# A change to a kernel

A Trainium2 kernel in Tile. Each change is traced through the code before it is run; then its result is given, and at the end why.

## The reference

~~~python
import numpy as np
import jax
import jax.numpy as jnp
def _softmax(x, axis=-1):
    return jax.nn.softmax(x, axis=axis)
def _gelu(x):
    return jax.nn.gelu(x, approximate=True)
def _silu(x):
    return jax.nn.silu(x)
def _sigmoid(x):
    return jax.nn.sigmoid(x)
def _layernorm(x, axis=-1, eps=1e-5):
    m = jnp.mean(x, axis=axis, keepdims=True)
    v = jnp.var(x, axis=axis, keepdims=True)
    return (x - m) / jnp.sqrt(v + eps)
def _scatter_add(tgt, idx, src, axis=0):
    return tgt.at[idx].add(src)
def _segment_sum(src, seg, n):
    return jax.ops.segment_sum(src, seg, n)
kernel_name = 'mk_adj_resnorm_d2_adj_512_ea45e1'
def setup_inputs(seed: int = 0):
    np.random.seed(seed)
    _w = jnp.asarray
    def _rec_inputs():
        import jax
        import jax.numpy as jnp
        _gk = jax.random.key(seed)
        x = -0.0005207 + 1.001 * jax.random.normal(jax.random.fold_in(_gk, 1), (3327, 512), jnp.float32)
        _a = jax.random.bernoulli(jax.random.fold_in(_gk, 2), 0.00120228, (3327, 3327))
        _a = jnp.logical_or(_a, jnp.swapaxes(_a, -1, -2))
        _a = jnp.logical_or(_a, jnp.eye(3327, dtype=bool))
        _af = _a.astype(jnp.float32)
        adj = _af
        return x, adj
    x, adj = _rec_inputs()
    def _L0_gnn_setup():
        import jax, jax.numpy as jnp
        import numpy as np
        N, F, H, FO = (4096, 512, 4, 128)
        NEG_INF = -10000000000.0
        LRELU_ALPHA = 0.2
        key = jax.random.key(seed)
        k_x, k_a, k_w, k_as, k_an = jax.random.split(key, 5)
        X = jax.random.normal(k_x, (N, F), dtype=jnp.float32)
        A = (jax.random.uniform(k_a, (N, N)) < 0.01).astype(jnp.float32)
        A = jnp.minimum(A + jnp.eye(N, dtype=jnp.float32), 1.0)
        W = jax.random.normal(k_w, (H, F, FO), dtype=jnp.float32) * 0.05
        b = jnp.zeros((H, FO), dtype=jnp.float32)
        a_self = jax.random.normal(k_as, (H, FO), dtype=jnp.float32) * 0.05
        a_neigh = jax.random.normal(k_an, (H, FO), dtype=jnp.float32) * 0.05
        return {'X': X, 'A': A, 'W': W, 'b': b, 'a_self': a_self, 'a_neigh': a_neigh}
    _L0_gnn_all = _L0_gnn_setup()
    _L0_gnn_in = {k: v for k, v in _L0_gnn_all.items() if k in ('W', 'b', 'a_self', 'a_neigh', )}
    del _L0_gnn_all
    def _L1_gnn_setup():
        import jax, jax.numpy as jnp
        import numpy as np
        N = 6144
        D_IN = 512
        D_OUT = 512
        DENSITY = 0.005
        key = jax.random.key(seed)
        ks = jax.random.split(key, 12)
        x = jax.random.normal(ks[0], (N, D_IN), dtype=jnp.float32)
        adj_a = (jax.random.uniform(ks[1], (N, N)) < DENSITY).astype(jnp.float32)
        adj_b = (jax.random.uniform(ks[2], (N, N)) < DENSITY).astype(jnp.float32)
        W_sa = jax.random.normal(ks[3], (D_IN, D_OUT), dtype=jnp.float32) * (1.414 / np.sqrt(D_IN + D_OUT))
        a_sa = jax.random.normal(ks[4], (1, 2 * D_OUT), dtype=jnp.float32) * (1.414 / np.sqrt(1 + 2 * D_OUT))
        stdv = 1.0 / np.sqrt(D_OUT)
        W_gcnb = jax.random.uniform(ks[5], (D_IN, D_OUT), minval=-stdv, maxval=stdv, dtype=jnp.float32)
        b_gcnb = jax.random.uniform(ks[6], (D_OUT,), minval=-stdv, maxval=stdv, dtype=jnp.float32)
        s = 1.0 / np.sqrt(2 * D_IN)
        Wa = jax.random.uniform(ks[7], (1, 2 * D_IN), minval=-s, maxval=s, dtype=jnp.float32)
        ba = jax.random.uniform(ks[8], (1,), minval=-s, maxval=s, dtype=jnp.float32)
        Wb = jax.random.uniform(ks[9], (1, 2 * D_IN), minval=-s, maxval=s, dtype=jnp.float32)
        bb = jax.random.uniform(ks[10], (1,), minval=-s, maxval=s, dtype=jnp.float32)
        return {'x': x, 'adj_a': adj_a, 'adj_b': adj_b, 'W_sa': W_sa, 'a_sa': a_sa, 'W_gcnb': W_gcnb, 'b_gcnb': b_gcnb, 'Wa': Wa, 'ba': ba, 'Wb': Wb, 'bb': bb}
    _L1_gnn_all = _L1_gnn_setup()
    _L1_gnn_in = {k: v for k, v in _L1_gnn_all.items() if k in ('W_sa', 'a_sa', 'W_gcnb', 'b_gcnb', 'Wa', 'ba', 'Wb', 'bb', )}
    del _L1_gnn_all
    return {
        "x": x,
        "adj": adj,
        "L0_gnn_W": _L0_gnn_in["W"],
        "L0_gnn_b": _L0_gnn_in["b"],
        "L0_gnn_a_self": _L0_gnn_in["a_self"],
        "L0_gnn_a_neigh": _L0_gnn_in["a_neigh"],
        "L1_gnn_W_sa": _L1_gnn_in["W_sa"],
        "L1_gnn_a_sa": _L1_gnn_in["a_sa"],
        "L1_gnn_W_gcnb": _L1_gnn_in["W_gcnb"],
        "L1_gnn_b_gcnb": _L1_gnn_in["b_gcnb"],
        "L1_gnn_Wa": _L1_gnn_in["Wa"],
        "L1_gnn_ba": _L1_gnn_in["ba"],
        "L1_gnn_Wb": _L1_gnn_in["Wb"],
        "L1_gnn_bb": _L1_gnn_in["bb"],
    }
def reference(x, adj, L0_gnn_W, L0_gnn_b, L0_gnn_a_self, L0_gnn_a_neigh, L1_gnn_W_sa, L1_gnn_a_sa, L1_gnn_W_gcnb, L1_gnn_b_gcnb, L1_gnn_Wa, L1_gnn_ba, L1_gnn_Wb, L1_gnn_bb):
    import jax
    import jax.numpy as jnp
    def _L0_gnn_ref(X, A, W, b, a_self, a_neigh):
        import jax, jax.numpy as jnp
        import numpy as np
        N, F, H, FO = (4096, 512, 4, 128)
        NEG_INF = -10000000000.0
        LRELU_ALPHA = 0.2
        feats = jnp.einsum('nf,hfo->hno', X, W)
        e_s = jnp.einsum('hno,ho->hn', feats, a_self)
        e_n = jnp.einsum('hno,ho->hn', feats, a_neigh)
        logits = e_s[:, :, None] + e_n[:, None, :]
        logits = jnp.where(logits > 0, logits, LRELU_ALPHA * logits)
        logits = logits + NEG_INF * (1.0 - A)[None, :, :]
        attn = jax.nn.softmax(logits, axis=-1)
        out = jnp.einsum('hnm,hmo->hno', attn, feats)
        out = out + b[:, None, :]
        out = jnp.transpose(out, (1, 0, 2)).reshape(X.shape[0], -1)
        return jax.nn.relu(out)
    def _L1_gnn_ref(x, adj_a, adj_b, W_sa, a_sa, W_gcnb, b_gcnb, Wa, ba, Wb, bb):
        import jax, jax.numpy as jnp
        import numpy as np
        N = 6144
        D_IN = 512
        D_OUT = 512
        DENSITY = 0.005
        type_sum_a = adj_a @ x
        type_sum_b = adj_b @ x
        attn_a = jax.nn.sigmoid(jnp.concatenate([type_sum_a, x], axis=1) @ Wa.T + ba)
        attn_b = jax.nn.sigmoid(jnp.concatenate([type_sum_b, x], axis=1) @ Wb.T + bb)
        h = x @ W_sa
        Hd = h.shape[1]
        s_left = h @ a_sa[0, :Hd]
        s_right = h @ a_sa[0, Hd:]
        scores = s_left[:, None] + s_right[None, :]
        e = jnp.where(adj_a != 0, jnp.exp(-jax.nn.leaky_relu(scores, 0.01)), 0.0)
        attn = e / (jnp.sum(e, axis=1, keepdims=True) + 1e-05)
        x_a = attn @ h
        x_b = adj_b @ (x @ W_gcnb) + b_gcnb
        return jax.nn.sigmoid(attn_a * x_a + attn_b * x_b)
    x = _layernorm(x + _L0_gnn_ref(x, adj, L0_gnn_W, L0_gnn_b, L0_gnn_a_self, L0_gnn_a_neigh), axis=-1)
    x = _layernorm(x + _L1_gnn_ref(x, adj, adj, L1_gnn_W_sa, L1_gnn_a_sa, L1_gnn_W_gcnb, L1_gnn_b_gcnb, L1_gnn_Wa, L1_gnn_ba, L1_gnn_Wb, L1_gnn_bb), axis=-1)
    return x
~~~

## The kernel

This version passes the check below. Parts that the changes do not touch are left out, as marked.

~~~python
from contextlib import ExitStack
import concourse.bass as bass
import concourse.tile as tile
from concourse import mybir
from concourse.masks import make_identity
from concourse._compat import with_exitstack
F32 = mybir.dt.float32
AF = mybir.ActivationFunctionType
ALU = mybir.AluOpType
AX = mybir.AxisListType
PSUM = bass.MemoryType.PSUM
P = 128
LN_EPS = 1e-5
I32 = mybir.dt.int32
BF16 = mybir.dt.bfloat16
BIG = 1e30
# ... lines 17 to 23 stand in the diff
U = 6
GB = 7
AT = 12
NCOL = 8
GRP = 4
CH = 512
def halves_of(nt):
    return [
        [m0 + 4 * c + s for s in range(4) for c in range(4) if m0 + 4 * c + s < m1] for m0, m1 in ((0, 16), (16, nt))
    ]
def pairs_of(nt):
    ms = sum(halves_of(nt), [])
    return list(zip(ms[::2], ms[1::2]))
def row_bcast(src, n, offset=0):
    return bass.AP(tensor=src.tensor, offset=src.offset + offset, ap=[[0, P], [1, n]])
# ... lines 39 to 44 left out
def top8(nc, pool, dst, src, width, tag, i):
    for r in range(S // 8):
        nc.vector.max(dst[:, 8 * r : 8 * r + 8], src)
        if 8 * (r + 1) < S:
            rest = pool.tile([P, width], F32, tag=f"top{tag}", name=f"top{tag}{i}_{r}", bufs=2)
            nc.vector.match_replace(rest, dst[:, 8 * r : 8 * r + 8], src, 0.0)
            src = rest
@with_exitstack
def sparse_pass(
    ctx: ExitStack,
    tc: tile.TileContext,
    flag: bass.AP,
    x: bass.AP,
    xB: bass.AP,
# ... lines 59 to 64 stand in the diff
    a_neigh: bass.AP,
    W_sa: bass.AP,
    a_sa: bass.AP,
    W_g: bass.AP,
    b_g: bass.AP,
    Wa: bass.AP,
    ba: bass.AP,
    Wb: bass.AP,
    bb: bass.AP,
    out: bass.AP,
):
    nc = tc.nc
    N, F = out.shape
    NP = x.shape[0]
    H, FO = a_self.shape
    KT = F // P
    NT = NP // P
    assert len(CAPS) == NT == sum(NG) and NP == N + 1
    HC = F // 2 + H
    ROW = F + 2 * H
    chunks = list(range(0, NP, CH))
    T0 = (0, NG[0])
# ... lines 87 to 94 stand in the diff
            out=dst, out_offset=bass.IndirectOffsetOnAxis(ap=rows, axis=0), in_=src, in_offset=None,
            bounds_check=last, oob_is_err=last is None,
        ).ins
        tc.declare_no_dep(put, group=group, reason="their rows are disjoint")
        tc.add_to_no_dep_group(group, put)
        nc.gpsimd.nop(nofuse=True)
    x1a = ctx.enter_context(tc.tile_pool(name="x1a", bufs=1))
    x1 = [x1a.tile([P, NG[0], ROW], F32, name="x1a"), None]
    srt = [const.tile([P, n, LW], I32, name=f"srt{i}") for i, n in enumerate(NG)]
    ident = const.tile([P, P], F32, name="ident")
    ones = const.tile([P, P], F32, name="ones")
# ... lines 106 to 121 stand in the diff
    p0 = tc.alloc_tile_pool(name="p0", bufs=1, side="right")
    psl = tc.alloc_tile_pool(name="psl", bufs=1, space=PSUM, side="right")
    pj = tc.alloc_tile_pool(name="pj", bufs=1, side="left")
    psf = tc.alloc_tile_pool(name="psf", bufs=2, space=PSUM, side="left")
    w0 = pj.tile([P, KT, 2, HC], F32, name="w0")
    nc.sync.dma_start(w0, W0)
    a_rows = []
    for s, a in enumerate((a_neigh, a_self)):
        a_row = pj.tile([P, F], F32, name=f"a_row{s}")
        nc.scalar.dma_start(a_row, row_bcast(a, F))
        a_rows.append(a_row)
    xcs = {}
    def load_x(i):
        if i < len(chunks):
            cw = min(CH, NP - chunks[i])
            xc = xcs[i] = pj.tile([P, KT, CH], F32, tag="xc", name=f"xc{i}", bufs=3)
            nc.sync.dma_start(xc[:, :, :cw], xB[i] if cw == CH else xL)
    halves = halves_of(NT)
    loaded = {}
    def load_adj(i):
        cw = min(CH, NP - chunks[i])
        for q, (a, b) in enumerate(pairs_of(NT)):
            at = p0.tile([P, 2, CH], F32, tag="at", name=f"at{i}_{a}", bufs=AT)
            nc.sync.dma_start(at[:, :, :cw], adjB[i, q] if cw == CH else adjL[q])
# ... lines 146 to 151 left out
    for s in range(2):
        a_row = pj.tile([P, F], F32, name=f"asa_row{s}")
        nc.scalar.dma_start(a_row, row_bcast(a_sa, F, s * F))
        asa_rows.append(a_row)
    load_x(1)
# ... lines 157 to 162 stand in the diff
    nc.gpsimd.memset(pow2, 0.0)
    pq = p0.tile([P, 8], I32, name="pq")
    nc.gpsimd.iota(pq, pattern=[[-16, 8]], base=0, channel_multiplier=1)
    inside = p0.tile([P, 8], F32, name="inside")
    nc.vector.tensor_scalar(inside, pq, 0, None, ALU.is_ge)
    upto = p0.tile([P, 8], F32, name="upto")
    nc.vector.tensor_scalar(upto, pq, 15, None, ALU.is_le)
    nc.vector.tensor_mul(inside, inside, upto)
    nc.vector.tensor_scalar(inside, inside, 256.0, None, ALU.mult)
    nc.vector.tensor_scalar(pq, pq, 127, None, ALU.add)
# ... lines 173 to 178 stand in the diff
    )
    NM = max(NG)
    degs = p0.tile([P, ND, NM], F32, name="degs")
    nc.gpsimd.iota(
        degs, pattern=[[-1, ND], [0, NM]], base=ND - 1, channel_multiplier=0,
        allow_small_or_imprecise_dtypes=True,
    )
    before = p0.tile([P, P], F32, name="before")
    nc.gpsimd.memset(before, 1.0)
    nc.gpsimd.affine_select(
        before, before, pattern=[[1, P]], compare_op=ALU.is_gt, fill=0.0, base=0, channel_multiplier=-1
    )
    all1 = p0.tile([P, ND * NM], F32, name="all1")
# ... lines 192 to 198 stand in the diff
            (nc.vector, nc.gpsimd)[s].tensor_mul(
                prod,
                w0[:, :, hh, 0 : 2 * FO].rearrange("p k (h o) -> p k h o", h=2),
                a_rows[s][:, hh * 2 * FO : (hh + 1) * 2 * FO]
                .rearrange("p (k h o) -> p k h o", k=1, h=2)
                .to_broadcast([P, KT, 2, FO]),
            )
            nc.vector.tensor_reduce(w0[:, :, s, 2 * FO + 2 * hh : 2 * FO + 2 * hh + 2], prod, AX.X, ALU.add)
# ... lines 207 to 219 stand in the diff
            for s in range(2):
                src = w[0:1, s * F : (s + 1) * F].rearrange("o (k p) -> p (o k)", p=P)
# ... lines 222 to 227 stand in the diff
    for s in range(2):
        for k in range(KT):
# ... lines 230 to 235 stand in the diff
        xc = xcs[i]
        o = t * P - chunks[i]
        pf = psf.tile([P, 2, 512], F32, tag="pf", name=f"pf{t}")
        for k, hh in ((k, hh) for hh in range(2) for k in range(KT)):
            nc.tensor.matmul(
                pf[:, hh, :HC], xc[:, k, o : o + P], w0[:, k, hh, :], start=(k == 0), stop=(k == KT - 1)
            )
# ... lines 243 to 259 stand in the diff
            for m in ms:
                c, s = (m - 16 * half) // 4, (m - 16 * half) % 4
                nc.tensor.matmul(
# ... lines 263 to 268 stand in the diff
            )
    def turn_codes(i):
        for j in range(span(i)[1]):
            if j % 2 == 0:
                two = psl.tile([P, 2, 2 * P], F32, tag="pv", name=f"pv{i}_{j}", bufs=2)
            pv = pvs[i, j] = two[:, j % 2, :]
            for half, w in enumerate(widths):
                nc.tensor.transpose(
                    pv[:, half * P : half * P + w], vs[i][:w, half, j * P : (j + 1) * P], ident[:w, :w]
                )
    def top_codes(i):
        ent = ents[i] = p0.tile([P, 4, S], F32, tag="ent", name=f"ent{i}", bufs=2)
        for j in range(span(i)[1]):
            top8(nc, p0, ent[:, j, :], pvs[i, j][:, : P + widths[1]], P + widths[1], "v", f"{i}_{j}")
    def decode(i):
        _, nt, _, _ = span(i)
        ent = ents[i]
        bn = p0.tile([P, 4, S], I32, tag="bn", name=f"bn{i}")
        nc.vector.tensor_copy(bn[:, :nt], ent[:, :nt])
        nc.vector.tensor_scalar(bn[:, :nt], bn[:, :nt], 255, None, ALU.bitwise_and)
        code = codes_left[i] = p0.tile([P, 4, S], F32, tag="code", name=f"code{i}")
        nc.vector.tensor_sub(code[:, :nt], ent[:, :nt], bn[:, :nt])
        cand = cands[i] = p0.tile([P, 4, LEVELS, S], F32, tag="cand", name=f"cand{i}")
        bit = p0.tile([P, 4, S], F32, tag="bit", name=f"bit{i}")
        for lv in range(LEVELS):
            nc.vector.tensor_scalar(
                bit[:, :nt].bitcast(I32), code[:, :nt].bitcast(I32), 0x7F800000, None, ALU.bitwise_and
            )
            nc.vector.tensor_add(cand[:, :nt, lv, :], bit[:, :nt], bn[:, :nt])
            nc.vector.tensor_sub(code[:, :nt], code[:, :nt], bit[:, :nt])
    def pick(i):
        t0, nt, g, l0 = span(i)
        nc.vector.tensor_reduce(ovf[:, t0 : t0 + nt, 0], codes_left[i][:, :nt], AX.X, ALU.max)
        nc.vector.tensor_scalar(ovf[:, t0 : t0 + nt, 1], ents[i][:, :nt, S - 1], -255.0, None, ALU.add)
        key = p0.tile([P, 4, S], F32, tag="key", name=f"key{i}")
        for j in range(nt):
            top8(nc, p0, key[:, j, :], cands[i][:, j].rearrange("p l s -> p (l s)"), LEVELS * S, "c", t0 + j)
        nc.vector.tensor_scalar(ovf[:, t0 : t0 + nt, 2], key[:, :nt, S - 1], -255.0, None, ALU.add)
        some = p0.tile([P, 4, S], F32, tag="some", name=f"some{i}")
        nc.vector.tensor_scalar(some[:, :nt], key[:, :nt], 255.5, None, ALU.is_gt)
        nc.vector.tensor_reduce(deg[g][:, l0 : l0 + nt], some[:, :nt], AX.X, ALU.add)
        low = p0.tile([P, 4, S], I32, tag="low", name=f"low{i}")
        nc.vector.tensor_copy(low[:, :nt], key[:, :nt])
        nc.vector.tensor_scalar(low[:, :nt], low[:, :nt], 255, 4, ALU.bitwise_and, ALU.logical_shift_left)
        nc.vector.tensor_scalar(
            key[:, :nt].bitcast(I32), key[:, :nt].bitcast(I32), 23, None, ALU.logical_shift_right
        )
        nc.vector.tensor_add(low[:, :nt], low[:, :nt], key[:, :nt].bitcast(I32))
# ... lines 317 to 323 stand in the diff
        oh = p0.tile([P, ND * NM], F32, tag="oh", name=f"oh{g}")[:, : ND * n]
        nc.vector.tensor_tensor(
            oh.rearrange("p (v t) -> p v t", v=ND), degs[:, :, :n],
            deg[g].rearrange("p (o t) -> p o t", o=1).to_broadcast([P, ND, n]), ALU.is_equal,
        )
        hot[g] = oh
    def rank_b(g):
        n = NG[g]
# ... lines 332 to 337 left out
        tots = p0.tile([P, ND * NM], F32, tag="tots", name=f"tots{g}")[:, :w]
        nc.vector.tensor_copy(tots, tot[:, :w])
        cum = p0.tile([P, ND * NM], F32, tag="cum", name=f"cum{g}")[:, :w]
        nc.vector.tensor_tensor_scan(cum, all1[:, :w], tots, 0.0, ALU.mult, ALU.add)
# ... lines 342 to 344 left out
        rk = p0.tile([P, NM], F32, tag="rk", name=f"rk{g}")
        nc.vector.tensor_reduce(rk[:, :n], cum.rearrange("p (v t) -> p t v", v=ND), AX.X, ALU.add)
        ranki = p0.tile([P, NM], I32, tag="ranki", name=f"ranki{g}", bufs=2)
# ... lines 348 to 354 left out
    def sort(g, ranki, queue):
        put = lambda t: scatter(f"lists{g}", lists[g][:, :], ranki[:, t : t + 1], st[:, T0[g] + t, :])
        tasks.extend(lambda t=t: put(t) for t in range(NG[g]))
        tasks.append(lambda: queue.dma_start(srt[g], lists[g].rearrange("(t p) w -> p t w", p=P)))
        if g == 0:
            tasks.extend(lambda j=j: own_x(j) for j in range(NG[0]))
    def own_x(j):
        nc.gpsimd.indirect_dma_start(
            out=row1(j)[:, 0:F], out_offset=None, in_=x, in_offset=bass.IndirectOffsetOnAxis(ap=own(j), axis=0)
# ... lines 364 to 381 stand in the diff
            t = next(ts, None)
            if t is not None:
                features(t)
                later(3)
    NC0 = NG[0] * P // CH
    assert NG[0] * P % CH == 0
    more(3)
    rankis = [None, None]
    for i in range(len(chunks)):
# ... lines 391 to 397 left out
        decode(i)
        pick(i)
        if i == NC0 - 1:
            rank_a(0)
        more(4)
    later(len(tasks))
    rank_a(1)
    rankis[1] = rank_b(1)
    psf.release()
    pj.release()
    gp = ctx.enter_context(tc.tile_pool(name="gp", bufs=1))
# ... lines 409 to 427 stand in the diff
        nc.vector.bn_stats(st6, y)
        nc.vector.bn_aggr(mv, st6)
    def rsqrt(pool, mv, n, tag):
# ... lines 431 to 436 left out
        nc.vector.tensor_scalar(r.bitcast(I32), t.bitcast(I32), -1.0, float(0x5F3759DF), ALU.mult, ALU.add)
        for _ in range(3):
            nc.vector.tensor_mul(t, r, r)
            nc.vector.scalar_tensor_tensor(t, t, -0.5, v, ALU.mult, ALU.mult)
            nc.vector.scalar_tensor_tensor(r, t, 1.5, r, ALU.add, ALU.mult)
        nc.vector.scalar_tensor_tensor(d, mv[:, :n, 0], -1.0, r, ALU.mult, ALU.mult)
        return r, d
    class Norm:
# ... lines 445 to 447 left out
        def add(self, k, y):
            if self.mv is None:
# ... lines 450 to 455 left out
            self.first, self.mv = k + 1, None
            return done
    first = list(range(NG[0]))
# ... lines 459 to 477 stand in the diff
        nc.vector.tensor_mul(w[:, :c], w[:, :c], den.to_broadcast([P, c, H]))
    def attend(j):
# ... lines 480 to 488 stand in the diff
                else:
# ... lines 490 to 496 stand in the diff
        for k in range(KT):
            nc.tensor.transpose(pt[:, k, :], row1(j)[:, k * P : (k + 1) * P], ident)
    def columns2(j):
        xt1 = m0.tile([P, KT, P], F32, tag="xt1", name=f"xt1_{j}")
        nc.scalar.copy(xt1, turned[j])
        pcol = psx.tile([P, NCOL], F32, tag="pcol", name=f"pcol{j}", bufs=2)
        for k in range(KT):
            nc.tensor.matmul(pcol, xt1[:, k, :], v1[:, k, :], start=(k == 0), stop=(k == KT - 1))
        turned[j] = pcol
    def columns3(j):
        nc.vector.tensor_copy(row1(j)[:, F : F + NCOL], turned[j])
    def publish(j, scale, shift):
        row = row1(j)[:, 0:F]
        nc.scalar.activation(row, row, AF.Identity, scale=scale, bias=shift)
        col = row1(j)[:, F : F + NCOL]
# ... lines 512 to 518 stand in the diff
    sort(1, rankis[1], nc.sync)
    later(len(tasks))
    psl.release()
# ... lines 522 to 527 stand in the diff
        nc.tensor.matmul(psum, ones, v1[:, k, :], start=(k == 0), stop=(k == KT - 1))
    nc.vector.tensor_copy(v1sum, psum)
    norm = Norm(m0, "n0", {3, 7, 11, 15, 19, 22, 23, 24, 25})
    weigh_a(order0[0])
    weigh_b(order0[0])
    ready = [[], []]
# ... lines 534 to 541 stand in the diff
        ready = [ready[1], []]
        if 2 <= i < NT + 2:
            columns2(order0[i - 2])
        if i < NT:
            attend(order0[i])
# ... lines 547 to 553 stand in the diff
                k0, scale, shift = done
                ready[1] = [
                    (order0[k], scale[:, k - k0 : k - k0 + 1], shift[:, k - k0 : k - k0 + 1]) for k in range(k0, i)
# ... lines 557 to 565 left out
    m1 = ctx.enter_context(tc.tile_pool(name="m1", bufs=2))
# ... lines 567 to 571 left out
    by_len = sorted(range(NT), key=lambda j: CAPS[j])
# ... lines 573 to 576 left out
    while short or long:
        order += long[:1] + short[:1]
        short, long = short[1:], long[1:]
# ... lines 580 to 593 stand in the diff
        nc.vector.tensor_add(gate[:, 0:2], gate[:, 4:6], row1(j)[:, F + 4 : F + 6])
        for i in range(1, len(got[j])):
# ... lines 596 to 610 stand in the diff
                    left -= 1
# ... lines 612 to 634 stand in the diff
                elif s0 + i not in two:
                    single.append(g[:, i, 0:F])
        if not sums_of_two:
            plain[j] = ps.tile([P, F], F32, tag="acc", name=f"acc1_{j}", bufs=2)
# ... lines 639 to 645 stand in the diff
        src = sums[j] if half == 0 else zs[j, "sp"]
        pt = (ps, ps1)[half].tile([P, KT, P], F32, tag="pt", name=f"pt{half}_{j}")
        for k in range(KT):
            nc.tensor.transpose(pt[:, k, :], src[:, k * P : (k + 1) * P], ident)
        sT = zs[j, half] = m1.tile([P, KT, P], F32, tag=f"sT{half}", name=f"sT{half}_{j}")
        nc.scalar.copy(sT, pt)
# ... lines 652 to 658 left out
    norm = Norm(m1, "n1", ends)
    at_ = lambda i: order[i] if 0 <= i < NT else None
    for i in range(3):
        got[at_(i)] = gather(table1, at_(i))
# ... lines 663 to 666 left out
    for i in range(NT + 3):
        j, j1, jp, jpp = at_(i), at_(i + 1), at_(i - 1), at_(i - 2)
        if at_(i + 3) is not None:
            got[at_(i + 3)] = gather(table1, at_(i + 3))
        if jp is not None:
            sp = zs[jp, "sp"] = m1.tile([P, F], F32, tag="sp", name=f"sp{jp}")
            nc.scalar.activation(sp, plain[jp], AF.Copy, scale=gates[jp][:, 1:2])
            turn(jp, 0)
            turn(jp, 1)
        if j is not None:
            plain_sum(j, False)
            weighted(j, 0)
        if jpp is not None:
            za = zs[jpp] = m1.tile([P, F], F32, tag="za", name=f"za{jpp}", bufs=GRP + 3)
            nc.vector.scalar_tensor_tensor(za, bias_g, gates[jpp][:, 1:2], proj[jpp], ALU.mult, ALU.add)
            nc.scalar.activation(za, za, AF.Tanh, scale=0.5)
        if jp is not None:
            project(jp, 0)
        if j is not None:
            plain_sum(j, True)
            weighted(j, 1)
        if jp is not None:
# ... lines 689 to 691 left out
        if ready:
            k0, scale, shift = ready
# ... lines 694 to 729 left out
):
    nc = tc.nc
    N, F = x.shape
    H, _, FO = W0.shape
    KT = F // P
    NT = (N + P - 1) // P
# ... lines 736 to 750 left out
    const = ctx.enter_context(tc.tile_pool(name="const", bufs=1))
    ident = const.tile([P, P], F32, name="ident")
# ... lines 753 to 774 left out
    def normalise(pool, t0, tiles, stats):
        nt = len(tiles)
# ... lines 777 to 791 left out
    with tc.tile_pool(name="feats", bufs=1) as feats_pool:
        feats = feats_pool.tile([P, NT, F], F32, name="feats")
        with tc.tile_pool(name="p0", bufs=1) as p0, tc.tile_pool(name="p0s", bufs=2) as p0s, tc.tile_pool(
            name="p0ps", bufs=2, space=PSUM
        ) as ps0:
# ... lines 797 to 809 left out
            for c0 in range(0, N, CH):
# ... lines 811 to 813 left out
                for t in range(c0 // P, (c0 + cw + P - 1) // P):
                    r, o = rows(t), t * P - c0
                    pe = ps0.tile([P, 2 * H], F32, tag="pe", name=f"pe{t}")
                    pf = ps0.tile([P, F], F32, tag="pf", name=f"pf{t}")
# ... lines 818 to 832 left out
            MC = (N + NC3 - 1) // NC3
            for t in range(NT):
                r = rows(t)
                for c in range(NC3):
                    m0, mw = c * MC, min(MC, N - c * MC)
# ... lines 838 to 846 left out
            es = ecol[:, :, 0:H]
# ... lines 848 to 855 left out
        NB, G = 512, 4
        with tc.tile_pool(name="m0", bufs=2) as m0p, tc.tile_pool(name="m0o", bufs=1, space=PSUM) as pso, tc.tile_pool(
# ... lines 858 to 930 left out
    hg = ctx.enter_context(tc.tile_pool(name="hg", bufs=1))
    hf = hg.tile([P, NT, F], F32, name="hf")
    gf = hg.tile([P, NT, F], F32, name="gf")
    NCOL = 6
    pc = hg.tile([P, NT, NCOL], F32, name="pc")
# ... lines 936 to 938 left out
    with tc.tile_pool(name="p1", bufs=1) as p1, tc.tile_pool(name="p1s", bufs=2) as p1s, tc.tile_pool(
        name="p1ps", bufs=2, space=PSUM
    ) as ps1:
# ... lines 942 to 945 left out
        v1 = p1.tile([P, KT, NCOL], F32, name="v1")
# ... lines 947 to 981 left out
    NB = NJ * P
    with tc.tile_pool(name="m1", bufs=2) as m1p, tc.tile_pool(name="m1o", bufs=1, space=PSUM) as pso, tc.tile_pool(
        name="m1t", bufs=2, space=PSUM
    ) as pst:
        for n0 in range(0, N, NB):
# ... lines 987 to 995 left out
            acc = m1p.tile([P, 3, NB], F32, tag="acc", name=f"acc{n0}", bufs=1)
            nc.gpsimd.memset(acc, 0.0)
            pa = [pso.tile([P, F], F32, tag=f"pa{j}", name=f"pa{j}_{n0}") for j in range(len(tiles))]
            pb = [pso.tile([P, F], F32, tag=f"pb{j}", name=f"pb{j}_{n0}") for j in range(len(tiles))]
            for t0, g in groups(G):
                at = m1p.tile([P, G, NB], F32, tag="at", name=f"at{n0}_{t0}")
                load_adjT(at, t0, g, n0, nw)
                for t in range(t0, t0 + g):
# ... lines 1004 to 1010 left out
                    nc.vector.tensor_scalar(mb[:r, :nw], a, 0.0, -BIG, ALU.is_equal, ALU.mult)
# ... lines 1012 to 1014 left out
                    for j, tn in enumerate(tiles):
                        c = slice(j * P, j * P + rows(tn))
                        nc.tensor.matmul(pa[j][: rows(tn)], e[:r, c], hf[:r, t, :], start=first, stop=last)
                        nc.tensor.matmul(
                            pb[j][: rows(tn)], at[:r, t - t0, c], gf[:r, t, :], start=first, stop=last
                        )
                    nc.vector.tensor_add(acc[:r, 0, :nw], acc[:r, 0, :nw], ev)
                    for i in range(2):
                        nc.vector.scalar_tensor_tensor(
                            acc[:r, 1 + i, :nw], a, pc[:r, t, 2 + i : 3 + i], acc[:r, 1 + i, :nw], ALU.mult, ALU.add
                        )
            stats = m1p.tile([P, 4, 2], F32, tag="stats", name=f"stats1_{n0}")
            for j, t in enumerate(tiles):
                r = rows(t)
                pd = pst.tile([P, 3], F32, tag="pt", name=f"pd1_{t}")
                for i in range(3):
                    nc.tensor.matmul(
                        pd[:r, i : i + 1], acc[:, i, j * P : j * P + r], ones[:, 0:1], start=True, stop=True
                    )
                gate = m1p.tile([P, 4], F32, tag="gate", name=f"gate{t}")
                for i in range(2):
                    nc.scalar.activation(
                        gate[:r, i : i + 1], pd[:r, 1 + i : 2 + i], AF.Sigmoid, bias=gbias[:r, t, i : i + 1]
                    )
                nc.vector.tensor_scalar_add(gate[:r, 2:3], pd[:r, 0:1], 1e-5)
                nc.vector.reciprocal(gate[:r, 2:3], gate[:r, 2:3])
                nc.vector.tensor_mul(gate[:r, 3:4], gate[:r, 0:1], gate[:r, 2:3])
                za = m1p.tile([P, F], F32, tag="za", name=f"za{t}")
                zb = m1p.tile([P, F], F32, tag="zb", name=f"zb{t}")
                nc.scalar.activation(za[:r], pa[j][:r], AF.Copy, scale=gate[:r, 3:4])
                nc.vector.tensor_add(zb[:r], pb[j][:r], bias_g[:r])
                nc.vector.scalar_tensor_tensor(za[:r], zb[:r], gate[:r, 1:2], za[:r], ALU.mult, ALU.add)
# ... lines 1047 to 1049 left out
                st6 = m1p.tile([P, 6], F32, tag="st6", name=f"st6b_{t}")
                nc.vector.bn_stats(st6[:r], y)
                nc.vector.bn_aggr(stats[:r, j, :], st6[:r])
            normalise(m1p, f"b{n0}", tiles, stats)
# ... lines 1054 to 1064 stand in the diff
    import numpy as np
    F = x.shape[1]
    pad = -x.shape[0] % P
    xp = np.pad(x, [(0, pad), (0, 0)])
    NP = xp.shape[0]
    full = NP // CH * CH
    xt = xp.reshape(NP, F // P, P).transpose(2, 1, 0)
    at = np.pad(adj, [(0, pad), (0, pad)]).T.reshape(NP // P, P, NP)
    at = at[np.array(pairs_of(NP // P))].transpose(0, 2, 1, 3)
    H, _, FO = W0.shape
    w = W0.reshape(2, H // 2, F // P, P, FO).transpose(3, 2, 0, 1, 4).reshape(P, F // P, 2, H // 2 * FO)
    return {
        "x": xp,
        "xT": x.T,
        "xB": np.stack([xt[:, :, c : c + CH] for c in range(0, full, CH)]),
        "xL": xt[:, :, full:],
        "adj": adj,
# ... lines 1082 to 1087 stand in the diff
_INS = {
    "b0": "L0_gnn_b",
    "a_self": "L0_gnn_a_self",
    "a_neigh": "L0_gnn_a_neigh",
# ... lines 1092 to 1100 left out
def kernel(**inputs):
    import numpy as np
# ... lines 1103 to 1105 left out
    laid = laid_out(*(np.asarray(inputs[name]) for name in ("x", "adj", "L0_gnn_W")))
    laid.update((name, np.asarray(inputs[source])) for name, source in _INS.items())
    arrays, args = {}, {}
    for name, a in laid.items():
        a = np.ascontiguousarray(a)
        arrays[f"in_{name}"] = a
        args[name] = nc.dram_tensor(f"in_{name}", a.shape, mybir.dt.from_np(a.dtype), kind="ExternalInput").ap()
    shape = np.asarray(inputs["x"]).shape
    out = nc.dram_tensor("out_0", shape, F32, kind="ExternalOutput").ap()
    with tile.TileContext(nc) as tc:
        gat_then_gated_gnn(tc, *args.values(), out)
    return run_bass_kernel_spmd(nc, [arrays], core_ids=[0]).results[0]["out_0"]
~~~

## The check

Each version is built for the chip and then run in the instruction-level simulator with its race detector on. The run must end, and the outputs must be finite and agree with the reference within bounds. A version can fail by a data race, a semaphore race, a deadlock, NaN or inf, wrong values, a read of memory that it has not written, or a refusal by the build. The simulator fills memory that was never written with NaN and refuses most reads of bytes that still belong to an earlier tile. Tile gives a tile its slot at its first write; tiles of one tag take their slots in the order in which the code first writes them, while other ready work may be reordered; a deadlock over slots is found when the kernel is built.

## Change 1, to the kernel above

~~~diff
--- before.py
+++ after.py
@@ -17,7 +17,7 @@
 NEG = 1e10
 NG = (12, 14)
 S = 24
-CAPS = (23, 14, 12, 11, 10, 10, 9, 9, 8, 7, 7, 6) + (23, 14, 12, 12, 11, 10, 10, 9, 9, 8, 8, 7, 6, 5)
+CAPS = (22, 12, 11, 10, 9, 9, 8, 8, 7, 6, 6, 5) + (22, 13, 11, 10, 10, 9, 9, 8, 8, 7, 7, 6, 5, 4)
 LW = 32
 ND = 25
 LEVELS = 4
@@ -59,6 +59,7 @@
     xL: bass.AP,
     adjB: bass.AP,
     adjL: bass.AP,
+    diag: bass.AP,
     W0: bass.AP,
     b0: bass.AP,
     a_self: bass.AP,
@@ -87,8 +88,9 @@
     ctx.enter_context(tc.manual_schedule())
     const = ctx.enter_context(tc.tile_pool(name="const", bufs=1))
     dram = ctx.enter_context(tc.tile_pool(name="dram", bufs=1, space=bass.MemoryType.DRAM))
-    table0 = dram.tile([NP, ROW], F32, name="table0")
-    table1 = dram.tile([NP, ROW], F32, name="table1")
+    table0 = dram.tile([NP, 2, ROW], F32, name="table0")
+    table1 = dram.tile([NP, 2, ROW], F32, name="table1")
+    rows_of = lambda table: table.rearrange("n t w -> (n t) w")
     lists = [dram.tile([n * P, LW], I32, name=f"lists{i}") for i, n in enumerate(NG)]
     def scatter(group, dst, rows, src, last=None):
         put = nc.gpsimd.indirect_dma_start(
@@ -106,16 +108,15 @@
     bias0 = const.tile([P, F], F32, name="bias0")
     bias_g = const.tile([P, F], F32, name="bias_g")
     bias8 = const.tile([P, NCOL], F32, name="bias8")
-    over = const.tile([P, NT, S], F32, name="over")
-    valid = const.tile([P, NT, S], F32, name="valid")
     ovf = const.tile([P, NT, 3], F32, name="ovf")
     v1 = const.tile([P, KT, NCOL], F32, name="v1")
     v1sum = const.tile([P, NCOL], F32, name="v1sum")
+    selves = const.tile([P, NT], F32, name="selves")
     def place(j):
         return (0, j) if j < NG[0] else (1, j - NG[0])
     def own(j):
         g, i = place(j)
-        return srt[g][:, i, S : S + 1]
+        return srt[g][:, i, S + 1 : S + 2]
     def row1(j):
         g, i = place(j)
         return x1[g][:, i, :]
@@ -157,6 +158,7 @@
     for i in range(len(chunks)):
         load_adj(i)
         load_x(i + 2)
+    nc.sync.dma_start(table0[NG[0] * P : NP, 0, 0:F], x[NG[0] * P : NP, :])
     nc.vector.memset(ones, 1.0)
     make_identity(nc, ident)
     pow2 = p0.tile([P, 4, 32], BF16, name="pow2")
@@ -173,6 +175,8 @@
     nc.vector.tensor_scalar(pq, pq, 23, None, ALU.logical_shift_left)
     for s in range(4):
         nc.vector.tensor_mul(pow2[:, s, 8 * s : 8 * s + 8], inside, pq.bitcast(F32))
+    less1 = p0.tile([P, P], BF16, name="less1")
+    nc.vector.tensor_scalar(less1, ident, -1.0, None, ALU.mult)
     blk = p0.tile([P, 2], F32, name="blk")
     nc.gpsimd.iota(
         blk, pattern=[[P, 2]], base=0, channel_multiplier=1, allow_small_or_imprecise_dtypes=True
@@ -192,7 +196,8 @@
     nc.gpsimd.memset(all1, 1.0)
     st = p0.tile([P, NT, LW], I32, name="st")
     nc.gpsimd.memset(st, 0)
-    nc.gpsimd.iota(st[:, :, S], pattern=[[P, NT]], base=0, channel_multiplier=1)
+    nc.gpsimd.iota(st[:, :, 0], pattern=[[2 * P, NT]], base=1, channel_multiplier=2)
+    nc.gpsimd.iota(st[:, :, S + 1], pattern=[[P, NT]], base=0, channel_multiplier=1)
     for s in range(2):
         for hh in range(2):
             prod = pj.tile([P, KT, 2, FO], F32, tag="prod", name=f"prod{s}_{hh}", bufs=4)
@@ -207,13 +212,10 @@
     zrow = p0.tile([1, ROW], F32, name="zrow")
     nc.gpsimd.memset(zrow, 0.0)
     nc.gpsimd.memset(zrow[:, F : F + 1], BIG)
-    nc.gpsimd.dma_start(table1[N:NP, :], zrow)
+    nc.gpsimd.dma_start(table1[N:NP, 1, :], zrow)
     nrow = p0.tile([1, ROW], F32, name="nrow")
     nc.gpsimd.memset(nrow, 0.0)
     nc.gpsimd.memset(nrow[:, F : F + H], -BIG)
-    nc.gpsimd.memset(over, 0.0)
-    for j, c in enumerate(CAPS):
-        nc.gpsimd.memset(over[:, j, c:S], 1.0)
     nc.gpsimd.memset(v1, 0.0)
     with nc.allow_non_contiguous_dma(reason="four vectors of 512, onto partitions"):
         for i, w in enumerate((Wa, Wb)):
@@ -222,6 +224,7 @@
                 nc.gpsimd.dma_start(v1[:, :, 3 * s + 1 + i], src)
     nc.gpsimd.dma_start(bias0, row_bcast(b0, F))
     nc.gpsimd.dma_start(bias_g, row_bcast(b_g, F))
+    nc.gpsimd.dma_start(selves, diag)
     nc.gpsimd.memset(bias8, 0.0)
     nc.gpsimd.dma_start(bias8[:, 4:5], row_bcast(ba, 1))
     nc.gpsimd.dma_start(bias8[:, 5:6], row_bcast(bb, 1))
@@ -230,6 +233,8 @@
             prod = pj.tile([P, F], F32, tag="prod1", name=f"sprod{s}_{k}", bufs=2)
             nc.gpsimd.tensor_mul(prod, wsa0[:, k], asa_rows[s])
             nc.vector.tensor_reduce(v1[:, k, 3 - 3 * s : 4 - 3 * s], prod, AX.X, ALU.add)
+    nc.gpsimd.tensor_add(v1[:, :, 4:6], v1[:, :, 4:6], v1[:, :, 1:3])
+    nc.gpsimd.tensor_add(v1[:, :, 6], v1[:, :, 0], v1[:, :, 3])
     deg = [p0.tile([P, n], F32, name=f"deg{i}") for i, n in enumerate(NG)]
     def features(t):
         i = t * P // CH
@@ -243,17 +248,17 @@
         row = pj.tile([P, ROW], F32, tag="row", name=f"row{t}", bufs=4)
         nc.scalar.copy(row[:, 0:F].rearrange("p (h o) -> p h o", h=2), pf[:, :, 0 : F // 2])
         nc.scalar.copy(row[:, F:ROW].rearrange("p (h o) -> p h o", h=2), pf[:, :, F // 2 : HC])
-        nc.scalar.copy(st[:, t, S + 1 : S + 1 + H].bitcast(F32), pf[:, 1, F // 2 : HC])
-        nc.gpsimd.dma_start(table0[t * P : (t + 1) * P, :], row)
+        nc.scalar.copy(st[:, t, S + 2 : S + 2 + H].bitcast(F32), pf[:, 1, F // 2 : HC])
+        nc.gpsimd.dma_start(table0[t * P : (t + 1) * P, 1, :], row)
         if t == NT - 1:
-            nc.gpsimd.dma_start(table0[N:NP, F : F + H], nrow[:, F : F + H])
+            nc.gpsimd.dma_start(table0[N:NP, 1, F : F + H], nrow[:, F : F + H])
     widths = [32 * ((len(ms) + 3) // 4) for ms in halves]
     vs, pvs, ents, cands, codes_left = {}, {}, {}, {}, {}
     def span(i):
         t0 = chunks[i] // P
         return (t0, min(CH, NP - chunks[i]) // P, *place(t0))
     def make_codes(i):
-        nt = span(i)[1]
+        own0, nt = span(i)[:2]
         v = vs[i] = p0.tile([P, 2, CH], F32, tag="v", name=f"v{i}", bufs=2)
         for half, ms in enumerate(halves):
             pc = psl.tile([P, CH], F32, tag=f"pc{half}", name=f"pc{half}_{i}")
@@ -263,6 +268,11 @@
                     pc[32 * c : 32 * c + 32, : nt * P], pow2[:, s, :], loaded[i, m],
                     start=(s == 0), stop=(m + 1 not in ms or s == 3),
                 )
+                if s == 0 and own0 // 4 == m // 4:
+                    for j in range(nt):
+                        nc.tensor.matmul(
+                            pc[32 * c : 32 * c + 32, j * P : (j + 1) * P], pow2[:, j, :], less1, start=False, stop=False
+                        )
             w = widths[half]
             nc.scalar.activation(
                 v[:w, half, : nt * P], pc[:w, : nt * P], AF.Identity, bias=blk[:w, half : half + 1]
@@ -317,7 +327,9 @@
         nc.vector.scalar_tensor_tensor(
             some[:, :nt], low[:, :nt], float(-135 - N), some[:, :nt], ALU.add, ALU.mult
         )
-        nc.vector.tensor_scalar(st[:, t0 : t0 + nt, 0:S], some[:, :nt], float(N), None, ALU.add)
+        nc.vector.tensor_scalar(
+            st[:, t0 : t0 + nt, 1 : S + 1], some[:, :nt], 2.0, float(2 * N + 1), ALU.mult, ALU.add
+        )
     hot = {}
     def rank_a(g):
         n = NG[g]
@@ -364,18 +376,20 @@
         )
     def covered():
         for g, n in enumerate(NG):
-            nc.vector.tensor_scalar(valid[:, T0[g] : T0[g] + n, :], srt[g][:, :, 0:S], N, None, ALU.is_lt)
+            nc.vector.tensor_scalar(
+                valid[:, T0[g] : T0[g] + n, :], srt[g][:, :, 1 : S + 1], 2 * N + 1, None, ALU.is_lt
+            )
         bad = m0.tile([P, 4], F32, name="bad")
         nc.vector.tensor_reduce(bad[:, 0:1], ovf, AX.XY, ALU.max)
         nc.vector.tensor_scalar(bad[:, 0:1], bad[:, 0:1], 0.0, None, ALU.is_gt)
         nc.vector.tensor_mul(over, over, valid)
         nc.vector.tensor_reduce(bad[:, 1:2], over, AX.XY, ALU.max)
-        nc.vector.tensor_reduce(bad[:, 2:3], valid[:, :, 0], AX.X, ALU.add)
-        nc.vector.tensor_scalar(bad[:, 2:3], bad[:, 2:3], -1.0, float(NT), ALU.mult, ALU.add)
+        nc.vector.tensor_scalar(selves, selves, 1.0, None, ALU.not_equal)
+        nc.vector.tensor_reduce(bad[:, 2:3], selves, AX.X, ALU.max)
         nc.vector.tensor_reduce(bad[:, 3:4], bad[:, 0:3], AX.X, ALU.add)
         pb = psx.tile([P, NCOL], F32, tag="pcol", name="pbad", bufs=2)
         nc.tensor.matmul(pb[:, 0:1], ones, bad[:, 3:4], start=True, stop=True)
-        nc.vector.tensor_scalar(flag, pb[0:1, 0:1], -1.0, None, ALU.add)
+        nc.vector.tensor_copy(flag, pb[0:1, 0:1])
     ts = iter(range(NT))
     def more(n):
         for _ in range(n):
@@ -409,19 +423,30 @@
     m0 = ctx.enter_context(tc.tile_pool(name="m0", bufs=2))
     ps = ctx.enter_context(tc.tile_pool(name="ps", bufs=1, space=PSUM))
     def gather(table, j):
-        n = (CAPS[j] + U - 1) // U
-        w = (CAPS[j] + n - 1) // n
         g, i = place(j)
+        ahead = 0 if table is table1 else 1 + g
+        n = (CAPS[j] + ahead + U - 1) // U
+        w = (CAPS[j] + ahead + n - 1) // n
         got = []
-        for s0 in range(0, CAPS[j], w):
-            m = min(w, CAPS[j] - s0)
+        for q0 in range(0, CAPS[j] + ahead, w):
+            m = min(w, CAPS[j] + ahead - q0)
             buf = gp.tile([P, U, ROW], F32, tag="g", name=f"g_{nc.next_id()}", bufs=GB)
-            for s in range(s0, s0 + m):
+            for q in range(q0, q0 + m):
+                s = q - ahead + 1
+                if ahead == 2 and q < 2:
+                    if q == 0:
+                        nc.gpsimd.indirect_dma_start(
+                            out=buf[:, 0:2, :].rearrange("p t w -> p (t w)"), out_offset=None,
+                            in_=table.rearrange("n t w -> n (t w)"),
+                            in_offset=bass.IndirectOffsetOnAxis(ap=own(j), axis=0),
+                        )
+                    continue
                 nc.gpsimd.indirect_dma_start(
-                    out=buf[:, s - s0, :], out_offset=None, in_=table[:, :],
+                    out=buf[:, q - q0, :], out_offset=None, in_=rows_of(table),
                     in_offset=bass.IndirectOffsetOnAxis(ap=srt[g][:, i, s : s + 1], axis=0),
                 )
-            got.append((s0, m, buf))
+            o = 1 if ahead == 2 and q0 == 0 else 0
+            got.append((q0 + o - ahead + 1, m - o, buf, o))
         return got
     def stats(pool, y, mv):
         st6 = pool.tile([P, 6], F32, tag="st6", name=f"st6_{nc.next_id()}")
@@ -459,19 +484,19 @@
     order0 = first[-2:][::-1] + first[:-2] + list(range(NG[0], NT))
     got, ws, accs = {}, {}, {}
     def weigh_a(j):
-        c = CAPS[j]
+        c = CAPS[j] + 1
         g, i = place(j)
-        w = ws[j] = m0.tile([P, S, H], F32, tag="w", name=f"w{j}", bufs=3)
-        es = srt[g][:, i : i + 1, S + 1 : S + 1 + H].bitcast(F32)
-        for s0, n, buf in got[j]:
-            nc.vector.tensor_add(w[:, s0 : s0 + n, :], buf[:, :n, F : F + H], es.to_broadcast([P, n, H]))
+        w = ws[j] = m0.tile([P, S + 1, H], F32, tag="w", name=f"w{j}", bufs=3)
+        es = srt[g][:, i : i + 1, S + 2 : S + 2 + H].bitcast(F32)
+        for s0, n, buf, o in got[j]:
+            nc.vector.tensor_add(w[:, s0 : s0 + n, :], buf[:, o : o + n, F : F + H], es.to_broadcast([P, n, H]))
         nc.vector.scalar_tensor_tensor(w[:, :c], w[:, :c], 0.2, w[:, :c], ALU.mult, ALU.max)
         mx = m0.tile([P, 1, H], F32, tag="mx", name=f"mx{j}")
         nc.vector.tensor_reduce(mx[:, 0, :], w[:, :c].rearrange("p s h -> p h s"), AX.X, ALU.max)
         nc.vector.tensor_sub(w[:, :c], w[:, :c], mx.to_broadcast([P, c, H]))
         nc.scalar.activation(w[:, :c], w[:, :c], AF.Exp)
     def weigh_b(j):
-        c, w = CAPS[j], ws[j]
+        c, w = CAPS[j] + 1, ws[j]
         den = m0.tile([P, 1, H], F32, tag="den", name=f"den{j}")
         nc.vector.tensor_reduce(den[:, 0, :], w[:, :c].rearrange("p s h -> p h s"), AX.X, ALU.add)
         nc.vector.reciprocal(den, den)
@@ -480,9 +505,9 @@
         w = ws[j]
         acc = accs[j] = ps.tile([P, F], F32, tag="acc", name=f"acc{j}", bufs=2)
         nc.tensor.matmul(acc, ident, bias0, start=True, stop=False)
-        for s0, n, buf in got[j]:
+        for s0, n, buf, o in got[j]:
             for s in range(s0, s0 + n):
-                gv = buf[:, s - s0, 0:F].rearrange("p (h o) -> p h o", h=H)
+                gv = buf[:, o + s - s0, 0:F].rearrange("p (h o) -> p h o", h=H)
                 if s % 3 == 2:
                     for h in range(H):
                         nc.scalar.activation(gv[:, h, :], gv[:, h, :], AF.Copy, scale=w[:, s, h : h + 1])
@@ -490,7 +515,7 @@
                     nc.vector.tensor_tensor(
                         gv, gv, w[:, s, :].rearrange("p (h o) -> p h o", o=1).to_broadcast([P, H, FO]), ALU.mult
                     )
-                nc.tensor.matmul(acc, ident, buf[:, s - s0, 0:F], start=False, stop=(s == CAPS[j] - 1))
+                nc.tensor.matmul(acc, ident, buf[:, o + s - s0, 0:F], start=False, stop=(s == CAPS[j]))
     turned = {}
     def columns1(j):
         pt = turned[j] = psx.tile([P, KT, P], F32, tag="pt", name=f"x1t{j}", bufs=2)
@@ -512,7 +537,8 @@
         t = m0.tile([P, NCOL], F32, tag="shifted", name=f"shifted{j}")
         nc.vector.scalar_tensor_tensor(t, v1sum, shift, bias8, ALU.mult, ALU.add)
         nc.vector.scalar_tensor_tensor(col, col, scale, t, ALU.mult, ALU.add)
-        scatter("table1", table1[:, :], own(j), row1(j), N - 1)
+        g, i = place(j)
+        scatter("table1", rows_of(table1), srt[g][:, i, 0:1], row1(j), 2 * N - 1)
     AHEAD = 3
     for i in range(AHEAD):
         got[order0[i]] = gather(table0, order0[i])
@@ -522,6 +548,11 @@
     p0.release()
     x1b = ctx.enter_context(tc.tile_pool(name="x1b", bufs=1, side="right"))
     x1[1] = x1b.tile([P, NG[1], ROW], F32, name="x1b")
+    over = x1b.tile([P, NT, S], F32, name="over")
+    valid = x1b.tile([P, NT, S], F32, name="valid")
+    nc.vector.memset(over, 0.0)
+    for j, c in enumerate(CAPS):
+        nc.vector.memset(over[:, j, c:S], 1.0)
     psx = tc.alloc_tile_pool(name="psx", bufs=1, space=PSUM, side="right")
     psum = psx.tile([P, NCOL], F32, tag="pcol", name="pv1sum", bufs=2)
     for k in range(KT):
@@ -534,8 +565,6 @@
     for i in range(NT + 3):
         if i + AHEAD < NT:
             j = order0[i + AHEAD]
-            if j >= NG[0]:
-                own_x(j)
             got[j] = gather(table0, j)
         for args in ready[0]:
             publish(*args)
@@ -547,7 +576,8 @@
         if 0 < i <= NT:
             j = order0[i - 1]
             y = row1(j)[:, 0:F]
-            nc.vector.scalar_tensor_tensor(y, accs[j], 0.0, y, ALU.max, ALU.add)
+            xj = y if j < NG[0] else got[j][0][2][:, 0, 0:F]
+            nc.vector.scalar_tensor_tensor(y, accs[j], 0.0, xj, ALU.max, ALU.add)
             columns1(j)
             done = norm.add(i - 1, y)
             if done:
@@ -580,14 +610,15 @@
     order += last
     ew, gates, sums, plain, proj, zs = {}, {}, {}, {}, {}, {}
     def weights_a(j):
-        c = CAPS[j]
-        e = ew[j] = m1.tile([P, S], F32, tag="e", name=f"e{j}", bufs=3)
+        c = CAPS[j] + 1
+        e = ew[j] = m1.tile([P, S + 1], F32, tag="e", name=f"e{j}", bufs=3)
         gate = gates[j] = m1.tile([P, 12], F32, tag="gate", name=f"gate{j}", bufs=5)
-        for s0, n, g in got[j]:
+        nc.scalar.copy(e[:, 0:1], row1(j)[:, F + 6 : F + 7])
+        for s0, n, g, _ in got[j]:
             nc.vector.tensor_scalar(e[:, s0 : s0 + n], g[:, :n, F], row1(j)[:, F + 3 : F + 4], None, ALU.add)
         nc.vector.scalar_tensor_tensor(e[:, :c], e[:, :c], 0.01, e[:, :c], ALU.mult, ALU.max)
         nc.scalar.activation(e[:, :c], e[:, :c], AF.Exp, scale=-1.0, accum_out=gate[:, 2:3])
-        for i, (s0, n, g) in enumerate(got[j]):
+        for i, (s0, n, g, _) in enumerate(got[j]):
             nc.vector.tensor_reduce(
                 gate[:, 4 + 2 * i : 6 + 2 * i], g[:, :n, F + 1 : F + 3].rearrange("p s i -> p i s"), AX.X, ALU.add
             )
@@ -596,15 +627,15 @@
             nc.vector.tensor_add(gate[:, 0:2], gate[:, 0:2], gate[:, 4 + 2 * i : 6 + 2 * i])
         nc.scalar.activation(gate[:, 0:2], gate[:, 0:2], AF.Tanh, scale=0.5)
     def weights_b(j):
-        c, e, gate = CAPS[j], ew[j], gates[j]
+        c, e, gate = CAPS[j] + 1, ew[j], gates[j]
         nc.vector.tensor_scalar(gate[:, 2:3], gate[:, 2:3], 1e-5, None, ALU.add)
         nc.vector.tensor_scalar(gate[:, 0:2], gate[:, 0:2], 0.5, 0.5, ALU.mult, ALU.add)
         nc.vector.reciprocal(gate[:, 2:3], gate[:, 2:3])
         nc.vector.tensor_scalar(e[:, :c], e[:, :c], gate[:, 2:3], gate[:, 0:1], ALU.mult, ALU.mult)
     def paired(j):
-        left = 4 + (CAPS[j] >= 14)
+        left = 4 + (CAPS[j] >= 13)
         got_ = set()
-        for s0, n, g in got[j]:
+        for s0, n, g, _ in got[j]:
             for i in range(0, n - 1, 2):
                 if left:
                     got_.add(s0 + i)
@@ -612,23 +643,22 @@
         return got_
     def scaled_first(j):
         sw = sums[j] = m1.tile([P, F], F32, tag="sw", name=f"sw{j}")
-        nc.scalar.activation(sw, got[j][0][2][:, 0, 0:F], AF.Copy, scale=ew[j][:, 0:1])
+        nc.scalar.activation(sw, row1(j)[:, 0:F], AF.Copy, scale=ew[j][:, 0:1])
     def weighted(j, part):
         e, sw, two = ew[j], sums[j], paired(j)
         cut = max(two) + 2
-        for s0, n, g in got[j]:
+        for s0, n, g, _ in got[j]:
             for i in range(n):
                 s = s0 + i
                 if (s < cut) != (part == 0):
                     continue
-                if s:
-                    nc.vector.scalar_tensor_tensor(sw, g[:, i, 0:F], e[:, s : s + 1], sw, ALU.mult, ALU.add)
+                nc.vector.scalar_tensor_tensor(sw, g[:, i, 0:F], e[:, s : s + 1], sw, ALU.mult, ALU.add)
                 if s - 1 in two:
                     nc.vector.tensor_add(g[:, i, 0:F], g[:, i - 1, 0:F], g[:, i, 0:F])
     def plain_sum(j, sums_of_two):
         two = paired(j)
-        single, double = [], []
-        for s0, n, g in got[j]:
+        single, double = [row1(j)[:, 0:F]], []
+        for s0, n, g, _ in got[j]:
             for i in range(n):
                 if s0 + i - 1 in two:
                     double.append(g[:, i, 0:F])
@@ -639,7 +669,7 @@
         rows = double if sums_of_two else single
         for i, row in enumerate(rows):
             nc.tensor.matmul(
-                plain[j], ident, row, start=((not single or not sums_of_two) and i == 0),
+                plain[j], ident, row, start=(not sums_of_two and i == 0),
                 stop=(sums_of_two and i == len(rows) - 1),
             )
     def turn(j, half):
@@ -1054,11 +1084,11 @@
             for t in tiles:
                 r = rows(t)
                 nc.gpsimd.dma_start(out[t * P : t * P + r, :], x1[:r, t, :])
-def gat_then_gated_gnn(tc, x, xT, xB, xL, adj, adjT, adjB, adjL, W0, W0B, b0, a_self, a_neigh, *rest):
+def gat_then_gated_gnn(tc, x, xT, xB, xL, adj, adjT, adjB, adjL, diag, W0, W0B, b0, a_self, a_neigh, *rest):
     N = adj.shape[0]
     with tc.tile_pool(name="flag", bufs=1) as pool:
         flag = pool.tile([1, 1], I32, name="flag")
-        sparse_pass(tc, flag, x, xB, xL, adjB, adjL, W0B, b0, a_self, a_neigh, *rest)
+        sparse_pass(tc, flag, x, xB, xL, adjB, adjL, diag, W0B, b0, a_self, a_neigh, *rest)
         with tc.If(tc.nc.values_load(flag[0:1, 0:1]) > 0):
             dense_pass(tc, x[:N], xT, adj, adjT, W0, b0, a_self, a_neigh, *rest)
 def laid_out(x, adj, W0):
@@ -1082,6 +1112,7 @@
         "adjT": adj.T,
         "adjB": np.stack([at[:, :, :, c : c + CH] for c in range(0, full, CH)]),
         "adjL": at[:, :, :, full:],
+        "diag": np.pad(np.diagonal(adj), (0, pad), constant_values=1).reshape(NP // P, P).T,
         "W0": W0,
         "W0B": np.pad(w, [(0, 0), (0, 0), (0, 0), (0, H)]),
     }
~~~

### Trace

1. The diff, in order.
   - `CAPS` shrinks, and a `diag` input is added.
   - `table0` and `table1` become `[NP, 2, ROW]`, with a flat view `rows_of`.
   - `over` and `valid` move from `const` to `x1b`; `selves` is new; `own` moves to column S+1.
   - A sync DMA puts x into slot 0 of `table0` for rows 1536 to 3327.
   - `less1` is new in bf16. `st` gets new columns, and `v1` gets two adds.
   - `make_codes` subtracts an identity. List entries become 2*idx+1. `covered` uses `selves`.
   - `gather` takes `ahead` and a double-row read, and its tuples gain `o`.
   - `weigh_a`, `attend`, `publish`, `y`, the second layer's weights, the pairs and the plain sums follow.
   - `laid_out` adds `diag`.

2. Codes. For chunk i, `own0` is 4i and tile own0+j is source block m = own0+j. `halves_of` gives c = (m-16*half)//4 and s = m%4, so the self block has s = j. Does the extra matmul hit the right bits? At s == 0 of the matching c it uses `pow2[:, j, :]` with `less1` into `pc[32*c : 32*c + 32, j * P : (j + 1) * P]`.
   - First: i=0, own0=0, m=0, j=0..3. Middle: i=4, own0=16, half 1, c=0. Last: i=6, own0=24, nt=2, m=24, c=2, j=0 and 1.
   - The s=0 matmul starts the group over all nt*P columns, and m+1=25 is in `ms`, so it does not stop there. The additions precede s=1. Other c lie in other quadrants, and the Trainium skill's PSUM page makes zero regions per bank × quadrant. Both operands are bf16. This closes.

3. The padded row 3327 has an adjacency of 0 but still gets a bit subtracted. Does a negative code escape? It is the smallest of 224 entries, while the others are group indices below 256. The top 24 leave it out, and none passes `255.5`. The degree is 0, which `degs` (24 down to 0) covers.

4. Lists. `some` is 0 or idx-N, so times 2 plus 2N+1 gives 2N+1 or 2*idx+1. Column 0 holds 2(128t+p)+1, columns 1..24 the neighbours, column 25 the own id and columns 26..29 `es`. That is 30 of 32, and the memset covers the rest. `covered` tests `< 2*N+1`, consistent with the sentinel. `diag` is padded with 1, so a good run gives a flag of 0, and the former -1 correction goes with the count it served. A list beyond `CAPS` raises the flag and sends the run to the dense pass, so smaller caps alone do not give wrong values.

5. `over` and `valid` are late-bound names. `covered` also uses `psx`, allocated after both, so any call that works comes after the memsets of `over`. Their 4992 bytes leave `const` and return in `x1b` once `p0` is released. Net growth there is small (`selves`, one more column in `w` and `e`).

6. `gather` by hand.
   - Group 0, j=0: ahead=1, 23 entries, n=4, w=6; q=0 reads column 0, the own feature row.
   - Group 1, j=12: ahead=2, 24 entries, four buffers. q=0 fetches 2*ROW floats by own id, q=1 is skipped, q=2 reads s=1. The tuples are (0, 5, buf, 1), (5, 6, buf, 0), and so on to s=22, giving c=23.
   - `table1`: s0 starts at 1. `weigh_a` fills w[0..CAPS], and `attend` stops at s == CAPS. Indices agree.

7. Slots of tag `g`, GB=7. `order0` begins 11, 10, 0: 1+2+4 = 7. Tile 14 now needs 13 entries, three buffers, after tile 12 with 4 and tile 13 with 3. Its gather must wait for buffers of tile 12, the first of which is now held until the `y` of tile 12, at i=13. Can that cycle? `y` needs `accs` of 12 and the x slot, both earlier gathers. It follows `attend(13)`, which needs only tile 13's buffers, already held. The weights of 14 are needed only by `attend` at i=14, and the printed numbering puts `y` directly after `attend`, with nothing between. Scatters queued behind the blocked gather are not inputs of these. Adjacent counts reach 4+3 = 7 and no more. No cycle appears.

8. Who writes the bytes of the double read? Slot 0 columns 0:F come from `table0[NG[0] * P : NP, 0, 0:F]`, slot 1 from `features`. Group 1 ids lie in 1536..3327, so all those rows are covered. Slot 0 columns F:ROW, eight floats, are written by no printed line, yet `"n t w -> n (t w)"` transfers them. Does anything compute on them? `xj` takes `[:, 0, 0:F]`, and the weights take slot `o` = 1 with F:F+H. `attend` starts at slot 1. No arithmetic reads them. Whether the copying DMA itself is faulted for carrying NaN padding is the open point; the Trainium skill does not say.

9. `table1`: slot 0 stays unwritten, but every index used is odd. Scatter bound 2N-1 admits node N-1 and drops node N, whose slot 1 row is `zrow`. The zero row and the scatters cover every indexed row. The no-dependency group holds distinct rows.

10. Second layer. `v1` columns 4:6 gain 1:3, so `row1(j)[:, F + 4 : F + 6]` adds the self term of the neighbour sum; column 6 is columns 0+3, the self score, copied to e[0]. `publish` applies scale, shift and `v1sum` to all eight columns. Both adds are SBUF adds on GpSimd, after their DMAs and reductions by tracked dependency. `scaled_first` takes s=0 from `row1`, and `weighted` takes s ≥ 1.

11. `plain_sum`: `single` begins with `row1`, so the False call always starts the group. The smallest cap is 4 and still gives two pairs, so `double` is never empty and its last row stops. The in-place pair adds follow their weighted reads on VectorE. This closes.

12. `row1` of group 1 no longer has `own_x`; its first write is `y`, over 0:F, then `columns3` fills F:F+8, all 520 columns. The `x` slot of a buffer survives `attend`, which scales slots from 1 up.

13. Weighing: indices, sums, accumulation flags and slots all close. The riskiest access is the double-row gather over eight unwritten floats; what closes its use is `got[j][0][2][:, 0, 0:F]` with `o` = 1. The forecast is a pass, with an unwritten or NaN read at that gather as the main alternative.

Verdict before the run: it passes the check (chance of passing: 60 in 100).

### Result

The version produced NaN or inf.

~~~text
NonfiniteError: table0_66 has 1024 nan elements, 0.7692307692307693% of the runs that the gather moves
~~~

## Trying a fix

Step 8 left this open. `table0_66` is `table0`; 1024 NaN are 128 rows times columns F:ROW of slot 0, or 8 of 1040 floats, 0.769%. A repair must write them for rows 1536 to 3327; `table1` gathers only odd, written rows.

~~~diff
--- before.py
+++ after.py
@@ -160,4 +160,5 @@
         load_x(i + 2)
     nc.sync.dma_start(table0[NG[0] * P : NP, 0, 0:F], x[NG[0] * P : NP, :])
+    nc.sync.dma_start(table0[NG[0] * P : NP, 0, F:ROW], x[NG[0] * P : NP, 0 : 2 * H])
     nc.vector.memset(ones, 1.0)
     make_identity(nc, ident)
~~~

The second copy fills the eight floats per row with finite values from `x`, so all 1040 floats of a double row are written; nothing computes on the filler. No SBUF is added, and the bytes are disjoint from those of the first copy and of `features`. The new risk is one more wait on the sync queue, behind the adjacency loads. A later numeric fault could still have been hidden, but the indices traced agree. Chance of passing: 82 in 100.

The patched version passed the check.

The run confirms that the added copy removes the unwritten read; the patched version was not run on a chip. Columns F:ROW of slot 0 now hold floats of `x`, so the gather moves no unwritten element. As no arithmetic uses those floats, with or without the patch, the patch leaves the computation as it was and only quiets the check. Nothing of the change is given up, but 1792 short rows more are copied. "A repair must write them" is too strong: fetching only the written columns, in separate gathers, would also serve.

## Why change 1 failed

The rule comes from the message and the stated check: a gather is judged on all the elements it moves, whether or not anything later uses them. Before the change `table0` was `[NP, ROW]`, its rows were written whole by `features`, and a gather moved one such row.

Only the checker objects here. `xj` reads `[:, 0, 0:F]`, and `weigh_a` and `attend` start at `o` = 1, so the eight stray floats reach no arithmetic on a chip (not run).

The trace in hindsight. Step 8 found the exact bytes: "Slot 0 columns F:ROW, eight floats, are written by no printed line". It then asked only whether arithmetic reads them and left the copying DMA as an "open point". The printed check answers it: memory never written holds NaN, and a version can fail by a read of memory that it has not written. The gather is such a read. It does not depend on the schedule, since all group 1 tiles take the `ahead == 2` branch at q = 0.

Step 13 then let the harmlessness of the consumer close the access, although its own alternative was the true result.

The counts in steps 3, 5 and 7 hold on recount: 224 code entries; 4992 bytes for `over` and `valid`; seven buffers for tiles 11, 10 and 0, and 4+3 for tiles 12 and 13.

To carry over. When a change alters what a gather moves, or which columns of its source rows are filled, compare the full width that it moves with the columns that writers fill in each row. Under this checker an unwritten column that the gather moves fails even if nothing uses it afterwards.
